# A change to a kernel

A Trainium2 kernel in raw Bass. Each change is traced through the code before it is run; then its result is given, and at the end why.

## The inputs

From the reference program:

~~~python
kernel_name = 'mk_gnn_ffn_d2_gnn_r16_b7a4e7'
~~~

The reference program's inputs, by name, type and shape:

~~~text
x: float32 [6250, 256]
src: int32 [100000]
dst: int32 [100000]
edge_attr_64: float32 [100000, 64]
L0_gnn_W_fc: float32 [256, 256]
L0_gnn_W_e: float32 [64, 256]
L0_gnn_attn_h: float32 [8, 32]
L0_gnn_attn_e: float32 [8, 32]
L0_gnn_attn_t: float32 [8, 32]
L0_gnn_bias: float32 [8, 32]
L0_ffn_sW1: float32 [256, 256]
L0_ffn_sb1: float32 [256]
L0_ffn_sW2: float32 [256, 128]
L0_ffn_sb2: float32 [128]
L0_ffn_sW3: float32 [128, 256]
L0_ffn_sb3: float32 [256]
L0_ffn_eW1: float32 [4, 256, 128]
L0_ffn_eb1: float32 [4, 128]
L0_ffn_eW2: float32 [4, 128, 64]
L0_ffn_eb2: float32 [4, 64]
L0_ffn_eW3: float32 [4, 64, 256]
L0_ffn_eb3: float32 [4, 256]
L0_ffn_gW: float32 [256, 4]
L0_ffn_gb: float32 [4]
L1_gnn_W_src: float32 [256, 256]
L1_gnn_gamma: float32 [256]
L1_gnn_beta: float32 [256]
L1_ffn_router_w: float32 [32, 256]
L1_ffn_router_b: float32 [32]
L1_ffn_W1: float32 [32, 256, 64]
L1_ffn_b1: float32 [32, 64]
L1_ffn_W2: float32 [32, 64, 256]
L1_ffn_b2: float32 [32, 256]
~~~

## The kernel

This version passes the check below. Parts that the changes do not touch are left out, as marked.

~~~python
from contextlib import ExitStack, contextmanager
import concourse.bass as bass
from concourse import mybir
fp32 = mybir.dt.float32
bf16 = mybir.dt.bfloat16
i32 = mybir.dt.int32
u32 = mybir.dt.uint32
ALU = mybir.AluOpType
ACT = mybir.ActivationFunctionType
AX = mybir.AxisListType
P = 125
N, E, D = 6250, 100000, 256
NT = N // P
EP = 128
ES = 784
EA = EP * ES
EF = E // ES
EL = E - EF * ES
KD = D // 128
# ... lines 20 to 22 left out
NE, EH = 32, 64
HB = NE * EH // 128
NR = N + 2 + EP
RB = (N + 127) // 128
QB = 112
UT = 16
TL = (N + NE * 127) // 128
PW = D + 3
EPS = 1e-5
SLOPE = 0.2
LOW = -1.0e30
SKIP = 4000000
GT = 2
GC = GT * P
ds = bass.ds
# ... lines 38 to 42 left out
def hold(eng, sem, value, pace):
    eng.wait_ge(sem, value)
    eng.sem_inc(pace, 1)
# ... lines 46 to 71 left out
def program(nc, x, src, dst, edge_attr, W_fc, W_e, attn_h, attn_e, attn_t, bias, sW1, sb1, sW2, sb2, sW3, sb3,
            eW1, eb1, eW2, eb2, eW3, eb3, gW, gb, W_src, gamma, beta, router_w, router_b, W1, b1, W2, b2, out):
    ctx = ExitStack()
    def dram(name, shape, dt=fp32):
        return nc.dram_tensor(name, shape, dt, kind="Internal").ap()
    FT = dram("ft_rows", (N, D + H0))
    ETD = dram("et_rows", (N, H0))
    STARTD = dram("et_at_starts", (EA, H0))
    PRED = dram("score_parts", (EA, H0))
# ... lines 81 to 87 stand in the diff
        def sb(stack, name, shape, dt=fp32):
            return stack.enter_context(nc.sbuf_tensor(name, shape, dt))
        def ps(stack, name, shape, dt=fp32):
            return stack.enter_context(nc.psum_tensor(name, shape, dt))
        current = []
        def sem(name):
            current[-1][1].append(current[-1][0].enter_context(nc.semaphore(name)))
            return current[-1][1][-1]
        def gather_sem(name):
            return ctx.enter_context(nc.semaphore(name))
# ... lines 98 to 108 left out
        def sems(name, n):
            return [sem(f"{name}{k}") for k in range(n)]
        sem.gather = lambda name, n=1: [gather_sem(f"{name}{k}") for k in range(n)]
        pace = {e: ctx.enter_context(nc.semaphore(f"pace_{e}")) for e in ("pe", "act", "dve", "pool", "sp")}
        MEAN = sb(ctx, "MEAN", [P, NT])
        RSTD = sb(ctx, "RSTD", [P, NT])
        ST = sb(ctx, "ST", [P, NT * 6])
        ident = sb(ctx, "ident", [128, 128])
        iota = sb(ctx, "iota", [128, 128])
        below = sb(ctx, "below", [128, 128])
        ones = sb(ctx, "ones", [1, 128])
        epsc = sb(ctx, "epsc", [128, 1])
        DEG = sb(ctx, "DEG", [P, NT])
        RDEG = sb(ctx, "RDEG", [P, NT])
        FIRSTI = sb(ctx, "FIRSTI", [128, NT], i32)
        RANKI = sb(ctx, "RANKI", [128, NT], i32)
        SRCT = sb(ctx, "SRCT", [EP, ES], i32)
        RELT = sb(ctx, "RELT", [EP, ES])
        BASEI = sb(ctx, "BASEI", [1, ES], i32)
        GOES = sb(ctx, "GOES", [EP, ES])
# ... lines 129 to 131 left out
        X = GX[0:P, 0:NT * D]
        xm_in, bi_in = sem.gather("xm_in", len(XPARTS)), sem.gather("bias_in")[0]
        with ExitStack() as early:
            a_in = sem.gather("arows", SL)
            CONTU = sb(early, "CONTU", [128, ES // UT * EP + 1], bf16)
            WHOLE = sb(early, "WHOLE", [128, ES // UT])
            with phase():
# ... lines 139 to 145 stand in the diff
                attend(nc, sb, ps, sem, sems, pace, FT, PRED, CONTU, WHOLE, GX, a_in, ident, iota, SRCT, RELT, GOES, BASEI, ACC,
                       F, ffn_weights(F, sW1, sb1, sW2, sb2, sW3, sb3, eW1, eb1, eW2, eb2, eW3, eb3, gW, gb))
                rank_rows(nc, sb, ps, sem, sems, pace, "a", ident, None, ACC, RSUMD, x, X, xm_in, bias, F["BI"], bi_in)
            with phase():
                gated_experts(nc, sb, ps, sem, sems, RSUMD, RANKI, XND, F, xm_in, bi_in, X, ST, MEAN, RSTD, ident, ones, epsc,
                              SORTD)
        with phase(), ExitStack() as s:
            ACC = sb(s, "ACC1", [128, KD * NR])
            sum_segments(nc, sb, ps, sem, sems, pace, "b", XND, iota, SRCT, RELT, BASEI, ACC)
            rank_rows(nc, sb, ps, sem, sems, pace, "b", ident, W_src, ACC, RSUMD)
        M1 = sb(ctx, "M1", [128, KD, NE * EH])
        M2 = sb(ctx, "M2", [EH + 1, NE, D])
# ... lines 158 to 171 stand in the diff
        @block.gpsimd
        def _(pool):
            nc.gpsimd.memset(ident[:, :], 0.0).then_inc(set0, 1)
# ... lines 175 to 182 stand in the diff
            nc.gpsimd.affine_select(out=ident[:, :], in_=ident[:, :], compare_op=ALU.not_equal, fill=1.0,
                                    base=0, pattern=[[-1, 128]], channel_multiplier=1)
            nc.gpsimd.affine_select(out=below[:, :], in_=below[:, :], compare_op=ALU.is_gt, fill=0.0,
                                    base=0, pattern=[[1, 128]], channel_multiplier=-1)
def norm_stats(nc, sb, sem, tag, X, ST, MEAN, RSTD, epsc, rows=False):
    stats_done, sd_done = sem(f"stats_done_{tag}"), sem(f"sd_done_{tag}")
    with ExitStack() as s:
        MV = sb(s, f"MV{tag}", [P, NT, 2])
        SD = sb(s, f"SD{tag}", [P, NT])
        with nc.Block() as block:
            @block.vector
            def _(dve):
# ... lines 195 to 202 left out
                nc.vector.tensor_copy(MEAN[:, :], MV[:, :, 0]).then_inc(stats_done, 1)
                dve.wait_ge(sd_done, 1)
                nc.vector.reciprocal(RSTD[:, :], SD[:, :])
            @block.scalar
            def _(act):
                act.wait_ge(stats_done, 1)
                nc.scalar.activation(SD[:, :], MV[:, :, 1], ACT.Sqrt, bias=epsc[0:P, :]).then_inc(sd_done, 1)
def row_stats(nc, ST, X, i):
# ... lines 211 to 217 stand in the diff
    NGR = NT // GT
    XC = 5
    NX = NT // XC
# ... lines 221 to 223 left out
    with ExitStack() as s:
        X = GX[0:P, 0:NT * D]
# ... lines 226 to 235 left out
        xn = [sb(s, f"xn{k}", [P, GT, D]) for k in range(2)]
# ... lines 237 to 239 left out
        V = sb(s, "V", [EP, ES * H0])
# ... lines 241 to 256 left out
        INC = sb(s, "INC", [P, 2, NT])
        NEQ = sb(s, "NEQ", [P, NT])
        UN = sb(s, "UN", [P, NT])
# ... lines 260 to 272 left out
        pT = ps(s, "pT", [128, 512])
# ... lines 274 to 277 left out
        pQ = ps(s, "pQ", [128, 512])
        idx_set, ld, q_in, w_in, we_in = sem("idx_set"), sem("dst_in"), sem("src_in"), sem("w_in"), sem("we_in")
# ... lines 280 to 282 left out
        v_zero, zero_in = sem("v_zeroed"), sem("starts_zeroed")
# ... lines 284 to 290 left out
        dt_ready, deg_ready, tot, pre, first_ready = (sem("degrees_copied"), sem("degrees_T"), sem("node_totals"),
# ... lines 292 to 303 left out
        with nc.Block() as block:
            @block.sync
            def _(sp):
# ... lines 307 to 344 left out
                sp.dma_start(AE[:, :], attn_e.rearrange("h d -> (h d)").partition_broadcast(128)).then_inc(we_in, 16)
# ... lines 346 to 349 left out
                for c in range(ER):
                    load(c)
# ... lines 352 to 357 stand in the diff
                    if g > 0:
                        load(g - 1 + ER)
                    store(g)
                sp.dma_start(ETD.rearrange("(p i) h -> p (i h)", i=NT), ETS[0:P, :]).then_inc(etd_out, 16)
                n = NGR - 1 + ER
# ... lines 363 to 393 left out
                for h in range(2):
                    a = slice(h * HF * H0, (h + 1) * HF * H0)
                    sp.wait_ge(parts_ready, h + 1)
                    sp.dma_start(pv[:, a], V[:, a]).then_inc(parts_out, 16)
                sp.wait_ge(parts_out, 32)
            @block.gpsimd
            def _(pool):
                nc.gpsimd.memset(ETS[:, :], 0.0).then_inc(ets_zero, 1)
                nc.gpsimd.memset(V[:, :], 0.0).then_inc(v_zero, 1)
# ... lines 403 to 409 stand in the diff
                                            ETS[:, i * H0:(i + 1) * H0], None,
                                            bounds_check=EA - 1, oob_is_err=False).then_inc(st, 16)
                for k in range(2):
                    pool.wait_ge(stored[k], 32 * ((NGR + 1 - k) // 2))
# ... lines 414 to 419 left out
            def _(pe):
# ... lines 421 to 465 left out
                for b in range(NQ):
                    to, o = (pQ, b) if b < 4 else (pS, b - 4)
# ... lines 468 to 497 left out
                late = NGR + 10
# ... lines 499 to 509 left out
            def _(act):
                def copy_edges(c):
                    if c >= 2:
                        act.wait_ge(sc_ready, c - 1)
                    for h in range(2):
                        act.wait_ge(e_T[h], c + 1)
                        w = C // 4 * EP
                        nc.scalar.activation(eT[c % 2][:, h * w:(h + 1) * w], pE[h][:, 0:w], ACT.Copy).then_inc(e_copied[h], 1)
# ... lines 518 to 524 stand in the diff
                    a = slice(q * XC, (q + 1) * XC)
                    nc.scalar.activation(SD[:, a], MV[:, a, 1], ACT.Sqrt, bias=epsc[0:P, :]).then_inc(sd_done, 1)
                def copy_turned(g):
# ... lines 528 to 530 left out
                    nc.scalar.activation(xnT[g % 2][:, :], pT[:, 0:GT * KD * P], ACT.Copy).then_inc(xT_ready, 1)
# ... lines 532 to 559 left out
            def _(dve):
# ... lines 561 to 663 left out
                nc.vector.tensor_copy(TOT[:, :], INC[:, :, NT - 1]).then_inc(tot, 1)
                dve.drain()
                nc.vector.tensor_tensor(INC[:, 0, :], INC[:, 0, :], DEG[:, :], ALU.subtract)
                nc.vector.tensor_tensor(INC[:, 1, :], INC[:, 1, :], NEQ[:, :], ALU.subtract)
                nc.vector.tensor_scalar(UN[:, :], NEQ[:, :], 1.0, -float(SKIP), ALU.subtract, ALU.mult)
# ... lines 669 to 677 stand in the diff
                nc.vector.tensor_tensor_scan(RK[:, :], ONE[:, 0:1].to_broadcast([EP, ES]), RK[:, :], 0.0, ALU.mult, ALU.add)
                dve.drain()
                nc.vector.tensor_copy(TOTR[:, :], RK[:, ES - 1:ES]).then_inc(rtot, 1)
                dve.wait_ge(rpre, 1)
                nc.vector.tensor_scalar(OFF[:, :], pT[:, 0:1], 1.0, None, ALU.subtract)
# ... lines 683 to 711 left out
def attend(nc, sb, ps, sem, sems, pace, FT, PRED, CONTU, WHOLE, GX, g_in, ident, iota, SRCT, RELT, GOES, BASEI, ACC,
# ... lines 713 to 715 left out
    RW = D + H0
    with ExitStack() as s:
# ... lines 718 to 722 left out
        SC = sb(s, "SCT", [EP, H0, UT])
# ... lines 724 to 736 left out
        R = {n: sb(s, f"R_{n}", [H0, UT]) for n in ("pc", "mn", "d0", "d1", "ta", "tw", "tn", "sb", "sn", "be", "aw", "an")}
# ... lines 738 to 749 left out
        pQ = ps(s, "apQ", [128, 512])
        pV = ps(s, "apV", [128, 512])
        pL = ps(s, "apL", [128, 512])
# ... lines 753 to 797 left out
        e_ready, u_ready, v_ready, x_ready = sem("scores_T"), sem("scores_U"), sem("scores_less_max"), sem("scores_exp")
# ... lines 799 to 1018 left out
                    nc.vector.tensor_tensor(R["sb"][:, :], ends_of(GQ), XA[:, 1, :], ALU.mult)
# ... lines 1020 to 1100 left out
def sum_segments(nc, sb, ps, sem, sems, pace, tag, TABLE, iota, SRCT, RELT, BASEI, ACC):
    K = 8
    R = 4
    NG8 = ES // K
    with ExitStack() as s:
# ... lines 1106 to 1123 left out
        with nc.Block() as block:
# ... lines 1125 to 1152 left out
            def _(act):
                def group(r, g, k):
# ... lines 1155 to 1161 left out
                    nc.scalar.activation(HOT[k2][:, :, :], OFF[k2][:, :, :], ACT.Relu, bias=1.0,
                                         scale=-1.0).then_inc(hot[k2], 1)
# ... lines 1164 to 1186 left out
def rank_rows(nc, sb, ps, sem, sems, pace, tag, ident, weight, ACC, RSUMD, x=None, X=None, xm_in=None, bias=None, BI=None,
              bi_in=None):
    K = 7
    with ExitStack() as s:
        col = [sb(s, f"col{tag}{k}", [128, KD * 128]) for k in range(K)]
        row = [sb(s, f"rrow{tag}{k}", [128, D]) for k in range(K)]
        pT = [ps(s, f"pRT{tag}{k}", [128, 512]) for k in range(K)]
        W = sb(s, f"RWT{tag}", [128, KD, D])
        w_in = sem(f"rank_w_in_{tag}")
        c_ready, t_ready, r_ready, r_out = (sems(f"col_ready_{tag}", K), sems(f"rank_T_{tag}", K),
# ... lines 1197 to 1278 left out
def gated_experts(nc, sb, ps, sem, sems, RSUMD, RANKI, XND, F, x_in, bi_in, X, ST, MEAN, RSTD, ident, ones, epsc, SORTD):
    NB = NG * EH2 // 128
    YC = 5
# ... lines 1282 to 1285 left out
    with ExitStack() as s:
        S1, S2, S3, E1, E2, E3, OB3, GW, GBB, B1, B2, C1, C2, SEL, PADT, BI = (F[n] for n in (
            "S1", "S2", "S3", "E1", "E2", "E3", "OB3", "GW", "GBB", "B1", "B2", "C1", "C2", "SEL", "PADT", "BI"))
        Y = [sb(s, f"Y{k}", [128, YC * D]) for k in range(2)]
# ... lines 1290 to 1296 stand in the diff
        xn = [sb(s, f"fxn{k}", [P, D]) for k in range(GT)]
        xT = [sb(s, f"fxT{k}", [128, KD, GC]) for k in range(2)]
        h1 = sb(s, "h1", [128, KD, GC])
# ... lines 1300 to 1306 left out
        pT = ps(s, "fpT", [128, 512])
# ... lines 1308 to 1311 left out
        xn_ready, t_ready, x_ready = sem("fxn_ready"), sem("fxT_psum"), sem("fxT_ready")
        l_ready, w_ready, wt_ready, wt_copied, wb_ready, ex_ready, gx_ready = (
            sem("glogits"), sem("gweights"), sem("gwT"), sem("gwT_copied"), sem("gw_spread"), sem("gexp"), sem("gexp_in"))
        e2_ready, e2w_ready, o_ready, x_done = sem("e2_ready"), sem("e2w_ready"), sems("fout", GT), sem("x_updated")
        o_read, l_read = sems("fout_read", GT), sem("glogits_read")
        m_ready = sems("fmid", 3)
        m_read = sems("fmid_read", 3)
        NM = KD + 1 + NG + NB
        bank = [n % 3 for n in range(NM)]
        per = [bank.count(b) for b in range(3)]
# ... lines 1322 to 1334 stand in the diff
            def _(sp):
                sp.dma_start(SORTD.rearrange("(t p) c -> p t c", p=128),
                             PADT[:, :].unsqueeze(1).to_broadcast([128, TL, PW])).then_inc(cleared, 16)
                nv = XND.rearrange("(p i) d -> p (i d)", i=NT)
                for n, (i0, i1) in enumerate(pieces):
                    sp.wait_ge(n_ready, n + 1)
                    for one in PARTS:
                        sp.dma_start(nv[one, i0 * D:i1 * D], NROW[n % 2][one, 0:(i1 - i0) * D]).then_inc(n_out[n % 2], 16)
# ... lines 1343 to 1350 left out
            def _(dve):
# ... lines 1352 to 1375 left out
                def scale(r):
# ... lines 1377 to 1405 left out
                def normed(g):
                    for m in range(GT):
                        i = g * GT + m
                        nc.vector.tensor_scalar(xn[m][:, :], X[:, ds(i * D, D)], MEAN[:, ds(i, 1)],
                                                RSTD[:, ds(i, 1)], ALU.subtract, ALU.mult).then_inc(xn_ready, 1)
# ... lines 1411 to 1491 left out
                def normed(g, k):
                    act.wait_ge(t_ready, g + 1)
                    nc.scalar.activation(xT[k][:, :, :].rearrange("p c (k q) -> p k c q", q=P),
                                         pT[:, 0:GT * KD * P].rearrange("p (k c q) -> p k c q", c=KD, q=P),
                                         ACT.Copy).then_inc(x_ready, 1)
# ... lines 1497 to 1615 left out
def mean_layer(nc, sb, ps, sem, sems, pace, RSUMD, RANKI, RDEG, gamma, beta, W1, W2, b2, M1, M2, X, ST, MEAN,
               RSTD, ident, epsc):
    K = 5
    with ExitStack() as s:
        GA = sb(s, "GA", [128, KD])
        BE = sb(s, "BE", [128, KD])
# ... lines 1622 to 1636 stand in the diff
            @block.sync
            def _(sp):
                sp.dma_start(GA[:, :], gamma.rearrange("(k p) -> p k", p=128), allow_slow_non_contiguous=True).then_inc(w_in, 16)
                sp.dma_start(BE[:, :], beta.rearrange("(k p) -> p k", p=128), allow_slow_non_contiguous=True).then_inc(w_in, 16)
                n = 32
                for k in range(KD):
                    for q in range(4):
                        a = slice(q * NE // 4, (q + 1) * NE // 4)
                        sp.dma_start(M1[:, k, :].rearrange("p (e h) -> p e h", h=EH)[:, a, :],
                                     W1[a, k * 128:(k + 1) * 128, :].rearrange("e p h -> p e h")).then_inc(w_in, 16)
                        n += 16
                sp.dma_start(M2[0:EH, :, :], W2.rearrange("e h d -> h e d")).then_inc(w_in, 16)
                sp.dma_start(M2[EH:EH + 1, :, :], b2.rearrange("(o e) d -> o e d", o=1)).then_inc(w_in, 16)
# ... lines 1650 to 1702 stand in the diff
                        last.then_inc(t_ready[m], 1)
        agg, sq = sem("bn_agg"), sem("bn_sqrt")
# ... lines 1705 to 1724 left out
        with nc.Block() as block:
            @block.scalar
            def _(act):
                for m in range(K):
                    act.sem_inc(zt_ready[m], 1)
                with act.Fori(0, NT // K) as g:
                    for m in range(K):
                        hold(act, zt_ready[m], g + 1, pace["act"])
                        for c in range(KD):
                            last = nc.scalar.activation(zr[m][:, c, :], Z[:, c, ds((g * K + m) * P, P)], ACT.Relu,
                                                        bias=SH[:, c:c + 1], scale=SC[:, c:c + 1])
                        last.then_inc(zr_ready[m], 1)
            @block.tensor
            def _(pe):
                for m in range(K):
                    pe.sem_inc(zx_done[m], 1)
                with pe.Fori(0, NT // K) as g:
# ... lines 1742 to 1747 stand in the diff
            @block.vector
            def _(dve):
                with dve.Fori(0, NT // K) as g:
                    for m in range(K):
                        hold(dve, zt_ready[m], g + 2, pace["dve"])
                        v = X[:, ds((g * K + m) * D, D)]
                        nc.vector.tensor_tensor(v, v, pT[m][0:P, 0:D], ALU.add).then_inc(zx_done[m], 1)
# ... lines 1755 to 1766 stand in the diff
        FIRST = sb(s, "FIRSTM", [P, NE * NT])
        xn = [sb(s, f"rxn{k}", [P, GT, D]) for k in range(2)]
        xT = [sb(s, f"rxT{k}", [128, KD, GC]) for k in range(2)]
        LG = sb(s, "LGA", [P, NT, NE])
        HOTE = sb(s, "HOTE", [P, NE, NT])
        CUM = sb(s, "CUM", [P, NE, NT])
# ... lines 1773 to 1775 left out
        CTL = sb(s, "CTL", [P, NE])
        OFFS = sb(s, "OFFS", [P, NE])
        UNE = sb(s, "UNE", [P, NE])
        POSF = sb(s, "POSF", [P, NT])
        TEF = sb(s, "TEF", [1, TL])
        TEG = sb(s, "TEG", [1, TL])
# ... lines 1782 to 1787 stand in the diff
        cnt_ready, pre_ready, pay_ready = sem("expert_counts"), sem("expert_prefix"), sem("payload_rows")
        with nc.Block() as block:
# ... lines 1790 to 1796 stand in the diff
                nc.gpsimd.memset(ONEM[:, :], 1.0).then_inc(id_set, 1)
                nc.gpsimd.memset(FIRST[:, :], 1.0).then_inc(id_set, 1)
                nc.gpsimd.iota(IDF[:, :], pattern=[[1, NT]], base=0, channel_multiplier=NT,
                               allow_small_or_imprecise_dtypes=True).then_inc(id_set, 1)
                nc.gpsimd.iota(IDEC[:, :], pattern=[[-1, NE]], base=NE, channel_multiplier=0,
# ... lines 1802 to 1813 stand in the diff
                    if g >= 2:
                        act.wait_ge(l_ready, g - 1)
# ... lines 1816 to 1824 stand in the diff
                for c in range(KD):
                    last = nc.tensor.transpose(pT[0][:, c * NE:(c + 1) * NE], RWN[:, c * 128:(c + 1) * 128], ident[0:NE, 0:NE])
                last.then_inc(rt, 1)
                pe.wait_ge(rw_ready, 1)
                def turn(g):
                    k = g % 2
                    pe.wait_ge(xn_ready, (g + 1) * GT)
                    if g >= 2:
                        pe.wait_ge(x_ready, g - 1)
# ... lines 1834 to 1837 left out
                    last.then_inc(t_ready, 1)
                turn(0)
                for g in range(NGR):
                    k = g % 2
                    if g + 1 < NGR:
                        turn(g + 1)
# ... lines 1844 to 1854 stand in the diff
                nc.tensor.matmul(pC[0:P, 0:NE], below[0:P, 0:P], CNT[:, :], start=True, stop=True)
# ... lines 1856 to 1861 stand in the diff
                    k = g % 2
                    if g >= 2:
                        dve.wait_ge(t_ready, g - 1)
                    for m in range(GT):
                        i = g * GT + m
                        nc.vector.tensor_scalar(xn[k][:, m, :], X[:, i * D:(i + 1) * D], MEAN[:, i:i + 1],
                                                RSTD[:, i:i + 1], ALU.subtract, ALU.mult).then_inc(xn_ready, 1)
                norm(0)
                for g in range(NGR):
# ... lines 1871 to 1878 stand in the diff
                nc.vector.tensor_reduce(MX[:, :], LG[:, :, :], AX.X, ALU.max)
                dve.drain()
                nc.vector.tensor_tensor(LG[:, :, :], LG[:, :, :], over_experts(MX), ALU.is_equal)
                dve.drain()
                dve.wait_ge(id_set, 5)
                nc.vector.tensor_tensor(LG[:, :, :], LG[:, :, :], IDEC[:, :].unsqueeze(1).to_broadcast([P, NT, NE]), ALU.mult)
# ... lines 1885 to 1909 left out
                nc.vector.tensor_tensor(OFFS[:, :], OFFS[:, :], pC[0:P, 0:NE], ALU.add)
                dve.drain()
                nc.vector.tensor_tensor(CUM[:, :, :], CUM[:, :, :], OFFS[:, :].unsqueeze(2).to_broadcast([P, NE, NT]), ALU.add)
                dve.drain()
                nc.vector.tensor_tensor(CUM[:, :, :], CUM[:, :, :], HOTE[:, :, :], ALU.mult)
# ... lines 1915 to 1921 stand in the diff
                    nc.vector.tensor_tensor(ge, iota[0:1, q * HL:(q + 1) * HL].unsqueeze(2).to_broadcast([1, HL, NE]),
                                            CTL[0:1, :].unsqueeze(1).to_broadcast([1, HL, NE]), ALU.is_ge)
# ... lines 1924 to 1926 left out
                nc.vector.tensor_scalar(TEG[:, :], TEF[:, :], float(NE - 1), float(EH), ALU.min, ALU.mult)
                dve.drain()
                nc.vector.tensor_copy(TE1[:, :], TEG[:, :])
# ... lines 1930 to 1936 stand in the diff
    with ExitStack() as s:
        B1B = sb(s, "B1B", [128, NE * EH])
        T = [sb(s, f"sT{k}", [128, PW]) for k in range(TS)]
        ID = [sb(s, f"sID{k}", [128, 1], i32) for k in range(S)]
        xn = [sb(s, f"sxn{k}", [128, D]) for k in range(S)]
        xT = [sb(s, f"sxT{k}", [128, KD * 128]) for k in range(2)]
# ... lines 1943 to 1945 left out
        pT = [ps(s, f"spT{k}", [128, 512]) for k in range(2)]
        pH = [ps(s, f"spH{k}", [128, 512]) for k in range(2)]
# ... lines 1948 to 1954 stand in the diff
        h_psum, h_ready, r_psum, r_ready = sem("sh_psum"), sem("sh_ready"), sem("shT_psum"), sem("shT_ready")
        o_psum, o_ready = sem("so_psum"), sem("so_ready")
        with nc.Block() as block:
            @block.sync
            def _(sp):
                sp.dma_start(B1B[:, :], b1.rearrange("e h -> (e h)").partition_broadcast(128)).then_inc(b_in, 16)
                sp.wait_ge(put, 16 * NT)
                for j in range(TL):
                    if j >= TS:
                        sp.wait_ge(o_ready, j - TS + 1)
                    sp.dma_start(T[j % TS][:, :], SORTD[j * 128:(j + 1) * 128, :]).then_inc(t_in[j % TS], 16)
# ... lines 1966 to 1974 stand in the diff
                                            O[j % S][:, :], None, bounds_check=N - 1, oob_is_err=False).then_inc(out_done[j % S], 16)
                for k in range(S):
                    pool.wait_ge(out_done[k], 16 * ((TL - k + S - 1) // S))
# ... lines 1978 to 2098 left out
~~~

## The check

Each version is built for the chip and then run in the instruction-level simulator with its race detector on. The run must end, and the outputs must be finite and agree with the reference within bounds. A version can fail by a data race, a semaphore race, a deadlock, NaN or inf, wrong values, a read of memory that it has not written, or a refusal by the build. The simulator fills memory that was never written with NaN and refuses most reads of bytes that still belong to an earlier tile.

## Change 1, to the kernel above

~~~diff
--- before.py
+++ after.py
@@ -81,7 +81,7 @@
     CONTD = dram("edge_goes_on", (EA,), bf16)
     CONTP = dram("goes_on_by_tile", (UT, EA // UT), bf16)
     RANKD = dram("edge_rank", (EA,))
-    RSUMD = dram("sums_by_rank", (RB * 128, D))
+    RSUMD = dram("sums_by_rank", (RB * 128 + 1, D))
     XND = dram("normed_rows", (N, D))
     SORTD = dram("rows_by_expert", (TL * 128, PW))
     with ctx:
@@ -139,7 +139,7 @@
                 constants(nc, sem, ident, iota, below, ones, epsc, FIRSTI, RANKI)
                 front(nc, sb, ps, sem, sems, x, src, dst, edge_attr, W_fc, attn_h, attn_t, W_e, attn_e, GX, a_in, ident,
                       iota, below, epsc, FT, ETD, STARTD, PRED, CONTD, CONTP, RANKD, MEAN, RSTD, ST, DEG, RDEG, FIRSTI, RANKI,
-                      SRCT, RELT, GOES, BASEI, CONTU, WHOLE)
+                      SRCT, RELT, GOES, BASEI, CONTU, WHOLE, RSUMD)
             F = ffn_buffers(sb, early)
             with phase(), ExitStack() as s:
                 ACC = sb(s, "ACC0", [128, KD * NR])
@@ -158,14 +158,14 @@
         with phase():
             mean_layer(nc, sb, ps, sem, sems, pace, RSUMD, RANKI, RDEG, gamma, beta, W1, W2, b2, M1, M2, X, ST, MEAN, RSTD,
                        ident, epsc)
-        PAY = sb(ctx, "PAY", [P, NT, PW])
-        POSI = sb(ctx, "POSI", [P, NT], i32)
+        PAY = sb(ctx, "PAY", [128, NT, PW])
+        POSI = sb(ctx, "POSI", [128, NT], i32)
         TE1 = sb(ctx, "TE1", [1, TL], i32)
         TE2 = sb(ctx, "TE2", [1, TL], i32)
         with phase():
             norm_stats(nc, sb, sem, "d", X, ST, MEAN, RSTD, epsc)
-            route_tokens(nc, sb, ps, sem, sems, router_w, router_b, X, MEAN, RSTD, ident, iota, below, ones, PAY, POSI, TE1, TE2)
-            expert_tiles(nc, sb, ps, sem, sems, SORTD, PAY, POSI, TE1, TE2, M1, b1, M2, ident, out)
+            put = route_tokens(nc, sb, ps, sem, sems, router_w, router_b, X, MEAN, RSTD, ident, iota, below, ones, PAY, POSI, TE1, TE2, SORTD)
+            expert_tiles(nc, sb, ps, sem, sems, SORTD, put, TE1, TE2, M1, b1, M2, ident, out)
 def constants(nc, sem, ident, iota, below, ones, epsc, FIRSTI, RANKI):
     set0 = sem("const_set")
     with nc.Block() as block:
@@ -175,8 +175,8 @@
             nc.gpsimd.memset(below[:, :], 1.0).then_inc(set0, 1)
             nc.gpsimd.memset(ones[:, :], 1.0)
             nc.gpsimd.memset(epsc[:, :], EPS)
-            for one in (FIRSTI, RANKI):
-                nc.gpsimd.memset(one[:, :], SKIP)
+            nc.gpsimd.memset(FIRSTI[:, :], SKIP)
+            nc.gpsimd.memset(RANKI[:, :], RB * 128)
             nc.gpsimd.iota(iota[:, :], pattern=[[1, 128]], base=0, channel_multiplier=0,
                            allow_small_or_imprecise_dtypes=True)
             pool.wait_ge(set0, 2)
@@ -211,7 +211,7 @@
     nc.vector.bn_stats(ST[:, ds(i * 6, 6)], X[:, ds(i * D, D)])
 def front(nc, sb, ps, sem, sems, x, src, dst, edge_attr, W_fc, attn_h, attn_t, W_e, attn_e, GX, a_in, ident, iota, below,
           epsc, FT, ETD, STARTD, PRED, CONTD, CONTP, RANKD, MEAN, RSTD, ST, DEG, RDEG, FIRSTI, RANKI, SRCT, RELT, GOES, BASEI,
-          CONTU, WHOLE):
+          CONTU, WHOLE, RSUMD):
     C = 16
     NCH = ES // C
     WX = D + 2 * H0
@@ -352,6 +352,7 @@
                     load_x(2 + c)
                 sp.wait_ge(v_zero, 1)
                 sp.dma_start(STARTD.rearrange("(p j) h -> p (j h)", j=ES), V[:, :]).then_inc(zero_in, 16)
+                sp.dma_start(RSUMD[RB * 128:RB * 128 + 1, :], V[0:1, 0:D]).then_inc(zero_in, 16)
                 for q in range(2 + ER, NX):
                     load_x(q)
                 for g in range(NGR):
@@ -403,7 +404,7 @@
                 pool.wait_ge(etd_out, 16)
                 pool.indirect_dma_start(C0[:, :], None, ETD[:, :],
                                         bass.IndirectOffsetOnAxis(ap=DXI[:, 1:2], axis=0)).then_inc(c0_in, 16)
-                pool.wait_ge(zero_in, 16)
+                pool.wait_ge(zero_in, 32)
                 pool.wait_ge(first_ready, 1)
                 for i in range(NT):
                     pool.indirect_dma_start(STARTD[:, :], bass.IndirectOffsetOnAxis(ap=FIRSTI[:, i:i + 1], axis=0),
@@ -518,7 +519,7 @@
                 def keep(c):
                     act.wait_ge(sc_ready, c + 1)
                     if c == 0:
-                        act.wait_ge(zero_in, 16)
+                        act.wait_ge(zero_in, 32)
                     nc.scalar.activation(V[:, c * C * H0:(c + 1) * C * H0], pS[:, 0:C * H0], ACT.Copy).then_inc(v_ready, 1)
                 def root(q):
                     act.wait_ge(stats_done, q + 1)
@@ -669,9 +670,11 @@
                 nc.vector.tensor_scalar(RDEG[:, :], DEG[:, :], 1.0, None, ALU.max)
                 dve.drain()
                 dve.wait_ge(pre, 1)
-                for n, to in enumerate((FIRSTI, RANKI)):
-                    nc.vector.scalar_tensor_tensor(to[0:P, :], INC[:, n, :], pQ[0:P, 64 + n:65 + n], UN[:, :], ALU.add,
-                                                   ALU.add).then_inc(first_ready, 1)
+                nc.vector.scalar_tensor_tensor(FIRSTI[0:P, :], INC[:, 0, :], pQ[0:P, 64:65], UN[:, :], ALU.add,
+                                               ALU.add).then_inc(first_ready, 1)
+                nc.vector.scalar_tensor_tensor(INC[:, 1, :], INC[:, 1, :], pQ[0:P, 65:66], UN[:, :], ALU.add, ALU.add)
+                dve.drain()
+                nc.vector.tensor_scalar(RANKI[0:P, :], INC[:, 1, :], float(RB * 128), None, ALU.min)
                 nc.vector.reciprocal(RDEG[:, :], RDEG[:, :])
                 nc.vector.tensor_scalar(RK[:, :], CONT[:, :], -1.0, 1.0, ALU.mult, ALU.add)
                 dve.drain()
@@ -1290,7 +1293,7 @@
         MV = [sb(s, f"MVm{k}", [P, NT, 2]) for k in range(2)]
         SD = [sb(s, f"SDm{k}", [P, NT]) for k in range(2)]
         NROW = [sb(s, f"nrow{k}", [P, XC * D]) for k in range(2)]
-        y_zero, y_in, y_free = sem("y_zeroed"), sem.gather("y_in", 2), sem("y_free")
+        y_in, y_free = sem.gather("y_in", 2), sem("y_free")
         n_ready, n_out = sem("nrow_ready"), sems("nrow_out", 2)
         c_ready, r_ready, kc_ready, kr_ready = sem("rows_centred"), sem("rows_scaled"), sem("kept_centred"), sem("kept_scaled")
         cleared = sem("sorted_cleared")
@@ -1322,13 +1325,11 @@
         def gather(pool, q):
             if q >= 2:
                 pool.wait_ge(y_free, q - 1)
-            nc.gpsimd.memset(Y[q % 2][:, :], 0.0).then_inc(y_zero, 1)
-            pool.wait_ge(y_zero, q + 1)
             for m in range(YC):
                 i = q * YC + m
                 pool.indirect_dma_start(Y[q % 2][:, m * D:(m + 1) * D], None, RSUMD[:, :],
-                                        bass.IndirectOffsetOnAxis(ap=RANKI[:, i:i + 1], axis=0),
-                                        bounds_check=N - 1, oob_is_err=False).then_inc(y_in[q % 2], 16)
+                                        bass.IndirectOffsetOnAxis(ap=RANKI[:, i:i + 1], axis=0)
+                                        ).then_inc(y_in[q % 2], 16)
         NGR = NT // GT
         with nc.Block() as block:
             @block.sync
@@ -1622,15 +1623,16 @@
         Z = sb(s, "Z", [128, KD, N])
         BST = sb(s, "BST", [128, KD, NT, 6])
         BMV = sb(s, "BMV", [128, KD, 2])
+        NMR = sb(s, "NMR", [P, NT])
+        nmr = sem("mean_over_sd")
         SC = sb(s, "SC", [128, KD])
         SH = sb(s, "SH", [128, KD])
         Y = [sb(s, f"mY{k}", [128, K * D]) for k in range(2)]
-        idx = [sb(s, f"midx{k}", [128, K], i32) for k in range(2)]
         xn = [sb(s, f"mxn{k}", [P, D]) for k in range(K)]
         z = [sb(s, f"mz{k}", [P, D]) for k in range(K)]
         zr = [sb(s, f"zr{k}", [128, KD, P]) for k in range(K)]
         pT = [ps(s, f"mpT{k}", [128, 512]) for k in range(K)]
-        w_in, y_in, y_free, idx_ready = sem("bn_w_in"), sem.gather("my_in", 2), sems("my_free", 2), sems("midx_ready", 2)
+        w_in, y_in, y_free = sem("bn_w_in"), sem.gather("my_in", 2), sems("my_free", 2)
         x_ready, z_ready, t_ready, b_read = (sems("mxn_ready", K), sems("mz_ready", K), sems("mz_T", K),
                                              sems("mz_copied", K))
         with nc.Block() as block:
@@ -1650,53 +1652,63 @@
                 sp.wait_ge(w_in, n + 32)
             @block.gpsimd
             def _(pool):
-                with pool.Fori(0, NT // (2 * K)) as g:
-                    for k in range(2):
-                        hold(pool, y_free[k], g + 1, pace["pool"])
-                        nc.gpsimd.memset(Y[k][:, :], 0.0).then_inc(idx_ready[k], 1)
-                        nc.gpsimd.tensor_copy(idx[k][:, :], RANKI[:, ds((g * 2 + k) * K, K)]).then_inc(idx_ready[k], 1)
-                        hold(pool, idx_ready[k], g * 2 + 2, pace["pool"])
-                        for m in range(K):
-                            pool.indirect_dma_start(Y[k][:, m * D:(m + 1) * D], None, RSUMD[:, :],
-                                                    bass.IndirectOffsetOnAxis(ap=idx[k][:, m:m + 1], axis=0),
-                                                    bounds_check=N - 1, oob_is_err=False).then_inc(y_in[k], 16)
+                for q in range(NT // K):
+                    if q >= 2:
+                        pool.wait_ge(y_free[q % 2], q // 2)
+                    for m in range(K):
+                        i = q * K + m
+                        pool.indirect_dma_start(Y[q % 2][:, m * D:(m + 1) * D], None, RSUMD[:, :],
+                                                bass.IndirectOffsetOnAxis(ap=RANKI[:, i:i + 1], axis=0)
+                                                ).then_inc(y_in[q % 2], 16)
             @block.vector
             def _(dve):
-                for k in range(2):
-                    dve.sem_inc(y_free[k], 1)
-                with dve.Fori(0, NT // (2 * K)) as g:
-                    for k in range(2):
-                        c5 = g * 2 + k
-                        for m in range(K):
-                            nc.vector.tensor_scalar(xn[m][:, :], X[:, ds((c5 * K + m) * D, D)], MEAN[:, ds(c5 * K + m, 1)],
-                                                    RSTD[:, ds(c5 * K + m, 1)], ALU.subtract, ALU.mult).then_inc(x_ready[m], 1)
-                        hold(dve, y_in[k], g * (16 * K) + 16 * K, pace["dve"])
-                        for m in range(K):
-                            hold(dve, x_ready[m], c5 + 1, pace["dve"])
-                            nc.vector.scalar_tensor_tensor(z[m][:, :], Y[k][0:P, m * D:(m + 1) * D], RDEG[:, ds(c5 * K + m, 1)],
-                                                           xn[m][:, :], ALU.mult, ALU.add).then_inc(z_ready[m], 1)
-                        hold(dve, z_ready[K - 1], c5 + 1, pace["dve"])
-                        dve.sem_inc(y_free[k], 1)
-                        for m in range(K):
-                            hold(dve, b_read[m], c5 + 2, pace["dve"])
-                            for c in range(KD):
-                                nc.vector.bn_stats(BST[:, c, ds(c5 * K + m, 1), :].rearrange("p o f -> p (o f)"),
-                                                   Z[:, c, ds((c5 * K + m) * P, P)])
+                nc.vector.scalar_tensor_tensor(NMR[:, :], MEAN[:, :], -1.0, RSTD[:, :], ALU.mult, ALU.mult).then_inc(nmr, 1)
+                def columns(q):
+                    for m in range(K):
+                        dve.wait_ge(b_read[m], q + 2)
+                        for c in range(KD):
+                            i = q * K + m
+                            nc.vector.bn_stats(BST[:, c, i, :], Z[:, c, i * P:(i + 1) * P])
+                for q in range(NT // K):
+                    dve.wait_ge(y_in[q % 2], 16 * K * (q // 2 + 1))
+                    for m in range(K):
+                        i = q * K + m
+                        dve.wait_ge(x_ready[m], q + 1)
+                        last = nc.vector.scalar_tensor_tensor(z[m][:, :], Y[q % 2][0:P, m * D:(m + 1) * D], RDEG[:, i:i + 1],
+                                                              xn[m][:, :], ALU.mult, ALU.add)
+                        last.then_inc(z_ready[m], 1)
+                    dve.wait_ge(z_ready[K - 1], q + 1)
+                    dve.sem_inc(y_free[q % 2], 1)
+                    if q:
+                        columns(q - 1)
+                columns(NT // K - 1)
             @block.scalar
             def _(act):
-                with act.Fori(0, NT // K) as g:
+                act.wait_ge(nmr, 1)
+                def normed(q):
                     for m in range(K):
-                        hold(act, t_ready[m], g + 1, pace["act"])
-                        nc.scalar.activation(Z[:, :, ds((g * K + m) * P, P)],
-                                             pT[m][:, 0:2 * P].rearrange("p (c q) -> p c q", c=KD), ACT.Copy).then_inc(b_read[m], 1)
+                        i = q * K + m
+                        if q:
+                            act.wait_ge(z_ready[m], q)
+                        nc.scalar.activation(xn[m][:, :], X[:, i * D:(i + 1) * D], ACT.Identity, bias=NMR[:, i:i + 1],
+                                             scale=RSTD[:, i:i + 1]).then_inc(x_ready[m], 1)
+                normed(0)
+                for q in range(NT // K):
+                    for m in range(K):
+                        i = q * K + m
+                        act.wait_ge(t_ready[m], q + 1)
+                        nc.scalar.activation(Z[:, :, i * P:(i + 1) * P], pT[m][:, 0:2 * P].rearrange("p (c q) -> p c q", c=KD),
+                                             ACT.Copy).then_inc(b_read[m], 1)
+                    if q + 1 < NT // K:
+                        normed(q + 1)
             @block.tensor
             def _(pe):
                 for m in range(K):
                     pe.sem_inc(b_read[m], 1)
-                with pe.Fori(0, NT // K) as g:
+                for g in range(NT // K):
                     for m in range(K):
-                        hold(pe, z_ready[m], g + 1, pace["pe"])
-                        hold(pe, b_read[m], g + 1, pace["pe"])
+                        pe.wait_ge(z_ready[m], g + 1)
+                        pe.wait_ge(b_read[m], g + 1)
                         for c in range(KD):
                             last = nc.tensor.transpose(pT[m][:, c * P:(c + 1) * P], z[m][:, c * 128:(c + 1) * 128],
                                                        ident[0:P, 0:P])
@@ -1742,6 +1754,7 @@
                     for m in range(K):
                         hold(pe, zr_ready[m], g + 1, pace["pe"])
                         hold(pe, zx_done[m], g + 1, pace["pe"])
+                        nc.tensor.matmul(pT[m][:, D:D + 128], ident[:, :], ident[:, :], start=True, stop=True)
                         for c in range(KD):
                             last = nc.tensor.transpose(pT[m][0:P, c * 128:(c + 1) * 128], zr[m][:, c, :], ident[:, :])
                         last.then_inc(zt_ready[m], 1)
@@ -1755,12 +1768,12 @@
                     dve.drain()
                     for m in range(K):
                         row_stats(nc, ST, X, g * K + m)
-def route_tokens(nc, sb, ps, sem, sems, router_w, router_b, X, MEAN, RSTD, ident, iota, below, ones, PAY, POSI, TE1, TE2):
+def route_tokens(nc, sb, ps, sem, sems, router_w, router_b, X, MEAN, RSTD, ident, iota, below, ones, PAY, POSI, TE1, TE2, SORTD):
     NGR = NT // GT
     with ExitStack() as s:
         RWN = sb(s, "RWN", [NE, D])
         RW = sb(s, "RW", [128, KD, NE])
-        RB = sb(s, "RB", [1, NE])
+        RBB = sb(s, "RBB", [P, NE])
         ONEM = sb(s, "ONEM", [P, P])
         IDF = sb(s, "IDF", [P, NT])
         IDEC = sb(s, "IDEC", [P, NE])
@@ -1782,6 +1795,7 @@
         pT = [ps(s, f"rpT{k}", [128, 512]) for k in range(2)]
         pL = [ps(s, f"rpL{k}", [128, 512]) for k in range(2)]
         pC = ps(s, "rpC", [128, 512])
+        put, pads, pos_ready = sem.gather("tokens_sorted")[0], sem("pads_set"), sem("positions")
         w_in, rt, rw_ready, id_set = sem("rw_in"), sem("router_T"), sem("router_Tcopied"), sem("ids_set")
         xn_ready, t_ready, x_ready, l_ready, l_read = (sem("rxn_ready"), sem("rxT_psum"), sem("rxT_ready"),
                                                        sem("rlogits"), sem("rlogits_read"))
@@ -1790,7 +1804,7 @@
             @block.sync
             def _(sp):
                 sp.dma_start(RWN[:, :], router_w[:, :]).then_inc(w_in, 16)
-                sp.dma_start(RB[:, :], router_b.rearrange("(o e) -> o e", o=1)).then_inc(w_in, 16)
+                sp.dma_start(RBB[:, :], router_b.partition_broadcast(P)).then_inc(w_in, 16)
                 sp.wait_ge(w_in, 32)
             @block.gpsimd
             def _(pool):
@@ -1802,12 +1816,23 @@
                                allow_small_or_imprecise_dtypes=True).then_inc(id_set, 1)
                 pool.wait_ge(id_set, 4)
                 nc.gpsimd.memset(FIRST[:, :].rearrange("p (e i) -> p e i", i=NT)[:, :, 0], 0.0).then_inc(id_set, 1)
+                nc.gpsimd.memset(POSI[:, :], SKIP).then_inc(id_set, 1)
+                pool.wait_ge(id_set, 6)
+                nc.gpsimd.memset(PAY[96:128, :, :], 0.0).then_inc(pads, 1)
+                pool.wait_ge(pos_ready, 1)
+                pool.wait_ge(pay_ready, NGR + 1)
+                for i in range(NT):
+                    pool.indirect_dma_start(SORTD[:, :], bass.IndirectOffsetOnAxis(ap=POSI[:, i:i + 1], axis=0),
+                                            PAY[:, i, :], None, bounds_check=TL * 128 - 1, oob_is_err=False).then_inc(put, 16)
             @block.scalar
             def _(act):
-                act.wait_ge(id_set, 5)
-                nc.scalar.activation(PAY[:, :, D], MEAN[:, :], ACT.Copy)
-                nc.scalar.activation(PAY[:, :, D + 1], RSTD[:, :], ACT.Copy)
-                nc.scalar.activation(PAY[:, :, PW - 1], IDF[:, :], ACT.Copy).then_inc(pay_ready, 1)
+                def payload(g):
+                    if g == 0:
+                        act.wait_ge(pads, 1)
+                    nc.scalar.activation(PAY[0:P, g * GT:(g + 1) * GT, 0:D],
+                                         X[:, g * GT * D:(g + 1) * GT * D].rearrange("p (m d) -> p m d", d=D),
+                                         ACT.Copy).then_inc(pay_ready, 1)
+                late = 8
                 for g in range(NGR):
                     k = g % 2
                     act.wait_ge(t_ready, g + 1)
@@ -1816,9 +1841,13 @@
                     nc.scalar.activation(xT[k][:, :, :].rearrange("p c (k q) -> p k c q", q=P),
                                          pT[k][:, 0:GT * KD * P].rearrange("p (k c q) -> p k c q", c=KD, q=P),
                                          ACT.Copy).then_inc(x_ready, 1)
-                    nc.scalar.activation(PAY[:, g * GT:(g + 1) * GT, 0:D],
-                                         X[:, g * GT * D:(g + 1) * GT * D].rearrange("p (m d) -> p m d", d=D),
-                                         ACT.Copy).then_inc(pay_ready, 1)
+                    if g >= late:
+                        payload(g - late)
+                for g in range(NGR - late, NGR):
+                    payload(g)
+                nc.scalar.activation(PAY[0:P, :, D], MEAN[:, :], ACT.Copy)
+                nc.scalar.activation(PAY[0:P, :, D + 1], RSTD[:, :], ACT.Copy)
+                nc.scalar.activation(PAY[0:P, :, PW - 1], IDF[:, :], ACT.Copy).then_inc(pay_ready, 1)
             @block.tensor
             def _(pe):
                 pe.wait_ge(w_in, 32)
@@ -1844,11 +1873,13 @@
                     pe.wait_ge(x_ready, g + 1)
                     if g >= 2:
                         pe.wait_ge(l_read, g - 1)
+                    nc.tensor.matmul(pL[k][:, 256:512], ident[:, :], xT[k][:, :, :].rearrange("p c q -> p (c q)")[:, 0:256],
+                                     start=True, stop=True)
                     for m in range(GT):
                         o = pL[k][0:P, m * NE:(m + 1) * NE]
                         for c in range(KD):
-                            nc.tensor.matmul(o, xT[k][:, c, m * P:(m + 1) * P], RW[:, c, :], start=(c == 0), stop=False)
-                        last = nc.tensor.matmul(o, ones[:, 0:P], RB[:, :], start=False, stop=True)
+                            last = nc.tensor.matmul(o, xT[k][:, c, m * P:(m + 1) * P], RW[:, c, :], start=(c == 0),
+                                                    stop=(c == KD - 1))
                     last.then_inc(l_ready, 1)
                 pe.wait_ge(cnt_ready, 1)
                 pe.wait_ge(id_set, 1)
@@ -1856,6 +1887,7 @@
                 nc.tensor.matmul(pC[0:P, NE:2 * NE], ONEM[:, :], CNT[:, :], start=True, stop=True).then_inc(pre_ready, 1)
             @block.vector
             def _(dve):
+                dve.wait_ge(w_in, 32)
                 dve.wait_ge(rt, 1)
                 nc.vector.tensor_copy(RW[:, :, :], pT[0][:, 0:KD * NE].rearrange("p (c e) -> p c e", e=NE)).then_inc(rw_ready, 1)
                 def norm(g):
@@ -1871,8 +1903,9 @@
                     if g + 1 < NGR:
                         norm(g + 1)
                     dve.wait_ge(l_ready, g + 1)
-                    nc.vector.tensor_copy(LG[:, g * GT:(g + 1) * GT, :],
-                                          pL[g % 2][0:P, 0:GT * NE].rearrange("p (k e) -> p k e", e=NE)).then_inc(l_read, 1)
+                    nc.vector.tensor_tensor(LG[:, g * GT:(g + 1) * GT, :],
+                                            pL[g % 2][0:P, 0:GT * NE].rearrange("p (k e) -> p k e", e=NE),
+                                            RBB[:, :].unsqueeze(1).to_broadcast([P, GT, NE]), ALU.add).then_inc(l_read, 1)
                 dve.drain()
                 def over_experts(v):
                     return v[:, :].unsqueeze(2).to_broadcast([P, NT, NE])
@@ -1915,7 +1948,8 @@
                 dve.drain()
                 nc.vector.tensor_reduce(POSF[:, :], CUM[:, :, :].rearrange("p e i -> p i e"), AX.X, ALU.add)
                 dve.drain()
-                nc.vector.tensor_copy(POSI[:, :], POSF[:, :])
+                dve.wait_ge(id_set, 6)
+                nc.vector.tensor_copy(POSI[0:P, :], POSF[:, :]).then_inc(pos_ready, 1)
                 HL = TL // 2
                 ge = HOTE[0:1, :, :].rearrange("p e i -> p (e i)")[:, 0:HL * NE].rearrange("p (j e) -> p j e", e=NE)
                 for q in range(2):
@@ -1930,7 +1964,8 @@
                 nc.vector.tensor_scalar(TEF[:, :], TEG[:, :], float(D // EH), None, ALU.mult)
                 dve.drain()
                 nc.vector.tensor_copy(TE2[:, :], TEF[:, :])
-def expert_tiles(nc, sb, ps, sem, sems, SORTD, PAY, POSI, TE1, TE2, M1, b1, M2, ident, out):
+    return put
+def expert_tiles(nc, sb, ps, sem, sems, SORTD, put, TE1, TE2, M1, b1, M2, ident, out):
     S = 4
     TS = 16
     RG = 16
@@ -1948,7 +1983,6 @@
         pR = [ps(s, f"spR{k}", [128, 512]) for k in range(2)]
         pO = [ps(s, f"spO{k}", [128, 512]) for k in range(2)]
         b_in, one_set = sem("b1_in"), sem("hT_ones")
-        put = sem.gather("tokens_sorted")[0]
         out_done = sem.gather("rows_out", S)
         t_in = sems("sorted_in", TS)
         xn_ready, t_ready, x_ready = sem("sxn_ready"), sem("sxT_psum"), sem("sxT_ready")
@@ -1966,9 +2000,6 @@
                 sp.wait_ge(b_in, 16)
             @block.gpsimd
             def _(pool):
-                for i in range(NT):
-                    pool.indirect_dma_start(SORTD[:, :], bass.IndirectOffsetOnAxis(ap=POSI[:, i:i + 1], axis=0),
-                                            PAY[:, i, :], None).then_inc(put, 16)
                 for j in range(TL):
                     pool.wait_ge(o_ready, j + 1)
                     pool.indirect_dma_start(out[:, :], bass.IndirectOffsetOnAxis(ap=ID[j % S][:, :], axis=0),
~~~

### Trace

1. Hunks in order.
- RSUMD grows to RB*128+1 rows and is passed to `front`.
- PAY and POSI grow to 128 partitions. SORTD goes to `route_tokens`, which returns `put`.
- `constants` fills RANKI with RB*128 and FIRSTI with SKIP.
- `front` adds a DMA of V row 0 to the extra RSUMD row. The `zero_in` waits become 32. RANKI is built through INC[:,1,:] and a min.
- `gated_experts` drops the Y memset, `y_zero` and the bounds check.
- `mean_layer` adds NMR and `nmr` and drops idx. The Pool, DVE, ACT and PE loops are unrolled, and normalisation moves to ACT.
- The last `mean_layer` block gains a matmul into pT[m][:, 256:384].
- `route_tokens`: RB becomes RBB [P,NE]. It gains `put`, `pads`, `pos_ready`, POSI and PAY memsets, the scatter, delayed payload copies, a matmul into pL[k][:,256:512], and the bias on DVE.
- `expert_tiles` loses the scatter.

2. The zero row. RB = (6250+127)//128 = 49, so the row index is 6272 in a tensor of 6273 rows. `sp.wait_ge(v_zero, 1)` precedes both DMAs out of V. V has ES*H0 columns, and ES alone is 784, so 0:256 exists. Could ACT overwrite V while either DMA reads it? `keep(0)` waits for 32, the full total of two DMAs, so neither can be pending. Pool's STARTD scatter also waits for 32. The RSUMD stores in `rank_rows` are left out. The 49 tiles of 128 rows end at 6271; whether the hidden code slices by tile or rearranges the whole tensor cannot be seen.

3. RANKI. A node without edges has UN = 4,000,000, and `min` brings it to 6272. A real rank is below 6250 and survives. The in-place write of INC[:,1,:] follows the TOT copy and the drain after it. The subtraction feeding it and UN are separated from it by the drain after the RDEG max. The min reads INC after its own `dve.drain()`. Is the int32 output exact? All values are integers far below 2^24. Partitions 125 to 127 hold 6272 from the memset in an earlier block. `first_ready` now reaches only 1; the printed wait is `pool.wait_ge(first_ready, 1)`, for FIRSTI alone. Any wait in left-out lines is not known.

4. The `gated_experts` gather. Does any Y byte stay unwritten without the memset? The offset column spans 128 partitions and every value is at most 6272, so each DMA writes all 128 rows of its 256 columns; five cover 1280 = YC*D. Buffer reuse still waits on `y_free`. A node with no edges reads the zero row, which equals the old zero fill.

5. `mean_layer`, Pool and DVE. NT//K = 10. At q=0 and 1 Pool issues five DMAs each, and `y_in` reaches 80. At q=2 it waits `y_free[0]` >= 1, which DVE adds after finishing q=0; at q=4 it waits 2; at q=9 it waits `y_free[1]` >= 4, given after q=7. The `y_in` wait at q=9 is 80*5 = 400, all five rounds. DMAs of q+2 cannot enter this count early, because `y_free` gates them.

6. z reuse. DVE writes z(q) before `columns(q-1)`, so the old b_read wait no longer protects z from PE's transpose of q-1. What does? z(q) waits `x_ready[m]` >= q+1. ACT produces that in `normed(q)`, which stands after the copies of q-1, and those wait `t_ready[m]` >= q for every m. Those increments ride on the last transposes of q-1, so PE has finished reading z. At q=1: x_ready 2 follows t_ready 1 for all five. The chain holds on every trip.

7. xn reuse and Z. `normed(q)` waits `z_ready[m]` >= q, meaning DVE has read xn of q-1. NMR is signalled by `nmr` before the first use, and MEAN and RSTD come from an earlier phase. x*RSTD + (-MEAN*RSTD) equals the old normalisation up to rounding. `columns(q)` waits b_read >= q+2: PE's initial 1 plus q+1 copies. For q=9 that is 11, which is the final total. PE waits b_read >= g+1 before rewriting pT[m], so ACT's read of that bank is finished. ACT's increment cannot come ahead of PE's initial one, since t_ready follows it.

8. Is there a cycle? z(q) needs normed(q), which needs copies q-1, which need transposes q-1, which need z(q-1) and b_read >= q from copies q-2. The dependence only moves backwards in q. `columns(q-1)` needs the same copies. No cycle.

9. The extra matmul in the last block: pT[m] columns 256:384 are inside 512, fp32, 128 wide. It follows the `zx_done` hold, so DVE has left the bank. It clears the bank's bits, and no open accumulation is there; the transposes that follow overwrite. Its output is never read.

10. The router matmul. xT[k] flattens to 2*250 = 500 columns and 0:256 is taken. ACT wrote all 500, and `x_ready` is awaited. Output 256:512 ends exactly at the bank edge. `l_read` >= g-1 frees bank k from g-2. It precedes the c=0 start, so it cannot break the two-matmul sum. ACT's rewrite of xT waits `l_ready`, which is later on PE. RBB is loaded before DVE uses it: `dve.wait_ge(w_in, 32)` covers both loads. The DVE add has one PSUM tensor and one SBUF tensor; the Trainium skill's PSUM page allows at most one tensor input from PSUM, so it is legal.

11. PAY and POSI. `id_set` now totals 6. DVE waits 6 before writing POSI[0:P], so SKIP cannot land on top. PAY[96:128] starts on a quadrant and is zeroed before `pads`; ACT's first payload waits for it, and later ACT copies queue behind. Loop trips 8 to 24 make payloads 0 to 16, and the tail makes 17 to 24: 25 in all. The last copy brings `pay_ready` to 26 = NGR+1. IDF is read after `pads`, which follows `id_set` 6.

12. The scatter. Partitions 125 to 127 carry 4,000,000 against a bound of 80*128-1 = 10239, so they are dropped; their data are zeros, not unwritten bytes. Could a DMA outlive the block and read reused space? It reads PAY and POSI, both in `ctx`, and `put` is a context semaphore. SP waits 16*50 = 800 before loading SORTD. Pool's waits need only DVE and ACT progress, and neither waits for the scatter.

13. Space: NMR adds 200 bytes and idx leaves; PAY and POSI keep their bytes per partition. Growth is small.

14. No printed line yields a fault. The riskiest new access is DVE's z(q) write against PE's read of q-1, closed by ACT's `act.wait_ge(t_ready[m], q + 1)` standing before `normed(q + 1)`. What remains open is hidden: RSUMD's use in `rank_rows` and other waits on `first_ready`. The forecast is a pass.

Verdict before the run: it passes the check (chance of passing: 82 in 100).

### Result

The version passed the check.

## Why change 1 passed

A near version failed with a data race:

~~~text
PsumBankConflict: PSUM bank conflict (core 0): DVE READ(mpT0) and the earlier PE WRITE(mpT0) both use PSUM bank 0, partitions 0-31, and nothing orders them: the earlier instruction is PE instruction #6572 and engine DVE is only synchronized with PE instructions through #6571.
Prior Instruction I-50562 :  PE Matmult out=[dt.float32@mpT0_set+256:[[512, 128], [1, 128]]] in=[dt.float32@ident_set:[[128, 128], [1, 128]], dt.float32@ident_set:[[128, 128], [1, 128]]] start_tensor_calc=True stop_tensor_calc=True tile_size=(128, 128) tile_position=(0, 0) 
[cut]
~~~

From that version to this one:

~~~diff
--- before.py
+++ after.py
@@ -1755,7 +1755,7 @@
                         hold(pe, zr_ready[m], g + 1, pace["pe"])
                         hold(pe, zx_done[m], g + 1, pace["pe"])
+                        nc.tensor.matmul(pT[m][:, D:D + 128], ident[:, :], ident[:, :], start=True, stop=True)
                         for c in range(KD):
                             last = nc.tensor.transpose(pT[m][0:P, c * 128:(c + 1) * 128], zr[m][:, c, :], ident[:, :])
-                        nc.tensor.matmul(pT[m][:, D:D + 128], ident[:, :], ident[:, :], start=True, stop=True)
                         last.then_inc(zt_ready[m], 1)
             @block.vector
~~~

The fragile place is the added `nc.tensor.matmul(pT[m][:, D:D + 128], ident[:, :], ident[:, :], start=True, stop=True)` beside `last.then_inc(zt_ready[m], 1)`. DVE adds from `pT[m][0:P, 0:D]` after `hold(dve, zt_ready[m], g + 2, pace["dve"])`. The columns differ (256 to 383 against 0 to 255), but both lie in one 2 KiB bank and share quadrants.

Here the matmul comes after `hold(pe, zx_done[m], g + 1, pace["pe"])`, which shows that DVE's previous read is done, and before the transposes, the last of which carries the increment. The tensor engine page says matmuls complete in program order, so that increment covers the added write too.

In the near version the matmul stood after the transposes, while `last` still named a transpose. The message shows this: the write is `mpT0_set+256`, PE instruction #6572, and DVE is synchronized only through #6571, so the semaphore released DVE one instruction early. The deciding rule is in the message and in the PSUM page: a PE write and a DVE access to the same bank and quadrant must be ordered, whatever the columns. The simulator pass does not settle the chip; a chip run is not run.

The trace in hindsight. The forecast was right. Step 9 came closest: it placed the matmul after the `zx_done` hold and before "the transposes that follow". That closes the previous DVE read, but it never named `last.then_inc(zt_ready[m], 1)`, which closes the next one, and the final step ranked the z reuse as riskiest instead. The recounts agree: 6272, 80, 400, 11, 25 payloads, 26, 10239 and 800. Steps 2 and 3 left the `rank_rows` stores and unseen `first_ready` waits open; the pass settles for the simulator that neither fails there.

To carry over. When a PE instruction is added to a group that hands a PSUM bank to another engine, check that it stands before the instruction carrying the hand-off increment as well as after the wait that frees the bank, even if its columns are never read.
